# A change to a kernel

A Trainium2 kernel in raw Bass. Each change is traced through the code before it is run; then its result is given, and at the end why.

## The inputs

The reference program's inputs, by name, type and shape:

~~~text
x: float32 [16, 128, 128]
ctx_1024: float32 [16, 128, 128]
L0_xattn_Wq: float32 [128, 128]
L0_xattn_bq: float32 [128]
L0_xattn_Wk: float32 [128, 128]
L0_xattn_bk: float32 [128]
L0_xattn_Wv: float32 [128, 128]
L0_xattn_bv: float32 [128]
L0_xattn_Wo: float32 [128, 128]
L0_xattn_bo: float32 [128]
L0_ffn_router_w: float32 [128, 8]
L0_ffn_router_b: float32 [8]
L0_ffn_w1: float32 [8, 128, 1024]
L0_ffn_b1: float32 [8, 1024]
L0_ffn_w2: float32 [8, 512, 128]
L0_ffn_b2: float32 [8, 128]
~~~

## The kernel

This version passes the check below. Parts that the changes do not touch are left out, as marked.

~~~python
import concourse.bass as bass
from concourse import mybir
from contextlib import ExitStack
B = 16
S = 128
D = 128
HEADS = 16
HD = D // HEADS
E = 8
F = 512
PAIRS = B // 2
TOKENS = B * S
TILES = TOKENS // S + E - 1
TOKEN_COL, EXPERT_COL = 2 * D, 2 * D + 1
WIDTH = 2 * D + 2
NO_TOKEN = 2 * TOKENS
FIRST = 4
PARTS = 3
SLOTS = 6
ROWS = SLOTS * HD
DEPTH = 64
HALF = HEADS // 2
EPS = 1e-5
def xattn_ffn(nc, x, ctx_in, columns, row_vectors, w1, b1, w2, b2, out):
    f32, bf16, f16 = mybir.dt.float32, mybir.dt.bfloat16, mybir.dt.float16
    i32, u32 = mybir.dt.int32, mybir.dt.uint32
    ALU = mybir.AluOpType
    ACT = mybir.ActivationFunctionType
    X = mybir.AxisListType.X
    qk_dram = nc.dram_tensor("qk_stacked", (PAIRS, 2, ROWS, 2, HALF, 2 * S), bf16).ap()
    tiles_dram = nc.dram_tensor("tile_rows", (TILES * S, WIDTH), f32).ap()
    with ExitStack() as stack:
        def sb(name, shape, dt=f32):
            return stack.enter_context(nc.sbuf_tensor(name, shape, dt))
        def sem(name):
            return stack.enter_context(nc.semaphore(name))
        ident = sb("ident", [128, 128])
        ident_bf = sb("ident_bf", [128, 128], bf16)
# ... lines 39 to 42 left out
        number = sb("number", [128, E])
        token_no = sb("token_no", [128, 2], i32)
        empty = sb("empty", [128, WIDTH])
        eps = sb("eps", [128, 1])
        power = sb("power", [128, B])
        columns_sb = sb("columns_sb", [128, 4 * D + E + 3])
        wq_sb, wk_sb, wv_sb, wo_sb = (columns_sb[:, k * D:(k + 1) * D] for k in range(4))
# ... lines 50 to 73 left out
        rowmax = [sb(f"rowmax{u}", [128, HEADS]) for u in range(2)]
        maxres = [sb(f"maxres{u}", [128, HEADS]) for u in range(2)]
        maxparts = [sb(f"maxparts{u}", [128, 2, 8, HALF], bf16) for u in range(2)]
        maxT = [sb(f"maxT{u}", [128, S], bf16) for u in range(2)]
# ... lines 78 to 80 left out
        rsum = sb("rsum", [128, HEADS])
        att = sb("att", [128, HEADS, HD])
        attT = sb("attT", [128, S])
        rows = sb("rows", [128, 4, WIDTH])
        stats2 = sb("stats2", [128, 6])
        mv2 = [sb(f"mv2{u}", [128, 2]) for u in range(2)]
        var2 = [sb(f"var2{u}", [128, 1]) for u in range(2)]
        rstd2 = [sb(f"rstd2{u}", [128, 1]) for u in range(2)]
        x2T = sb("x2T", [128, S])
        logits = sb("logits", [128, 2, E])
        top = sb("top", [128, 2, 8])
        topi = sb("topi", [128, 2, 8], u32)
        onehot = sb("onehot", [128, 2, E], bf16)
        seen = sb("seen", [128, E], bf16)
        filled = sb("filled", [128, E])
        current = sb("current", [128, E])
        another = sb("another", [128, E])
        origin = sb("origin", [128, E])
        handed_out = sb("handed_out", [128, 1])
        counts = sb("counts", [128, 3 * E])
        short = sb("short", [128, E])
        one_more = sb("one_more", [128, E])
        current_now = sb("current_now", [128, E])
        jump = sb("jump", [128, E])
        added = [sb(f"added{k}", [128, 4 + E]) for k in range(4)]
        grown = sb("grown", [128, E])
        in_new = sb("in_new", [128, 2, E])
        place = sb("place", [128, 2, E])
        placef = sb("placef", [128, 2])
        zero = sb("zero", [128, 2], u32)
        placei = sb("placei", [128, 2], u32)
        place_at = sb("place_at", [128, 2], u32)
        numbers = [sb(f"numbers{q}", [128, 1], u32) for q in range(4)]
        expert = [sb(f"expert{q}", [1, 1], u32) for q in range(4)]
# ... lines 115 to 123 left out
        bank = [stack.enter_context(nc.psum_tensor(f"bank{n}", [128, 512], f32)) for n in range(8)]
# ... lines 125 to 134 left out
        a_mm, max_ok, maxparts_ok, maxT_mm, maxT_ok = (
            sem(n) for n in ("a_mm", "max_ok", "maxparts_ok", "maxT_mm", "maxT_ok"))
        b_mm, probs_ok, vpad_ok, pv_mm, oT_ok, o_mm, att_ok, attT_mm, attT_ok, wo_mm = (
            sem(n) for n in ("b_mm", "probs_ok", "vpad_ok", "pv_mm", "oT_ok", "o_mm", "att_ok",
                             "attT_mm", "attT_ok", "wo_mm"))
        x2_var, x2_rstd, x2n_ok, x2T_mm, x2T_ok, lg_mm, lg_read = (
            sem(n) for n in ("x2_var", "x2_rstd", "x2n_ok", "x2T_mm", "x2T_ok", "lg_mm", "lg_read"))
        onehot_ok, rank_mm, rank_read, counts_ok, jump_ok, routed, wo_read = (
            sem(n) for n in ("onehot_ok", "rank_mm", "rank_read", "counts_ok", "jump_ok", "routed", "wo_read"))
        tiles_empty = sem("tiles_empty")
        placed = [sem("placed0"), sem("placed1")]
        loaded = [sem(f"loaded{q}") for q in range(4)]
# ... lines 147 to 151 left out
        N_IN_FFN = 3 * E + 1
        def wait(eng, s, value):
            if isinstance(value, int) and value <= 0:
                return
            eng.wait_ge(s, value)
        def run_front(eng, ahead, step, depth=1, before_last=lambda: None):
            for k in range(depth):
                ahead(k, k % 2)
            for k in range(2):
                ahead(k + depth, (k + depth) % 2)
                step(k, k % 2, 0)
            with eng.Fori(1, PAIRS // 2 - 1) as i:
                for u in range(2):
                    ahead(2 * i + u + depth, (u + depth) % 2)
                    step(2 * i + u, u, i)
            for k in range(PAIRS - 2, PAIRS):
                if k + depth < PAIRS:
                    ahead(k + depth, (k + depth) % 2)
                if k == PAIRS - 1:
                    before_last()
                step(k, k % 2, k // 2)
        def slot(slot_fn, b):
            slot_fn(b, b // 2, b % 2, b // 2 % 2, 0 <= b < B, b + 1 < B, 1 <= b <= B, 2 <= b <= B + 1,
                    b % 2 == 0 and b >= 4)
        def run_slots(eng, slot_fn):
            for b in range(4):
                slot(slot_fn, b)
            with eng.Fori(1, B // 4 - 1) as i:
                for k in range(4):
                    slot_fn(4 * i + k, 2 * i + k // 2, k % 2, k // 2, True, True, True, True, k % 2 == 0)
            for b in range(B - 4, B + 3):
                slot(slot_fn, b)
        def run_tiles(eng, step_fn):
            def peeled(j):
                step_fn(j, j // 4, j % 4, lambda k: 0 <= j + k < TILES)
            for j in range(4):
                peeled(j)
            with eng.Fori(1, (TILES - 3) // 4) as i:
                for q in range(4):
                    step_fn(4 * i + q, i, q, lambda k: True)
            for j in range(4 * ((TILES - 3) // 4), TILES + 2):
                peeled(j)
# ... lines 194 to 198 left out
            def write_parts(pair, u):
                sp.wait_ge(parts_ok, 2 * pair + 2)
                dst = qk_dram[bass.ds(pair, 1), :, :, :, :, :].rearrange(
                    "o q (r d) p i t -> (d p i) (o q r) t", r=SLOTS)
                sp.dma_start(dst, parts[u][:, :, :]).then_inc(qk_out[u], 16)
            def load_qk(pair, c):
                for h in range(2):
                    src = qk_dram[bass.ds(pair, 1), :, :, h, :, :].rearrange("o q k i t -> k (o q) (i t)")
                    dst = qk[c][64 * h:64 * h + ROWS, :, :, :].rearrange("k q i t -> k q (i t)")
                    sp.dma_start(dst, src).then_inc(qk_in, 16)
            def load_expert(e):
                sp.dma_start(w1_sb[:, bass.ds(e * (2 * F), 2 * F)],
                             w1[bass.ds(e, 1), :, :].rearrange("o p f -> (o p) f")).then_inc(in_ffn, 16)
                sp.dma_start(w2_sb[:, bass.ds(e * F, F)].rearrange("p (c d) -> p c d", d=D),
                             w2[bass.ds(e, 1), :, :].rearrange("o (c p) d -> p (o c) d", p=128)
                             ).then_inc(in_ffn, 16)
                sp.dma_start(b1_sb[:, bass.ds(e * (2 * F), 2 * F)],
                             b1[bass.ds(e, 1), :].rearrange("o f -> (o f)").partition_broadcast(128)
                             ).then_inc(in_ffn, 16)
# ... lines 218 to 232 left out
            def slot_fn(b, p, u, c, now, nxt, prev, prev2, route):
                if now and u == 0 and not (isinstance(p, int) and p in (0, PAIRS - 1)):
                    sp.wait_ge(qk_in, 32 * (p + 1))
                    wait(sp, b_mm, 4 * b)
                    load_qk(p + 1, 1 - c)
                if now and u == 1:
                    load_expert(p)
                if isinstance(b, int) and b == B - 1:
                    sp.dma_start(b2_sb[:, :], b2.partition_broadcast(128)).then_inc(in_ffn, 16)
            run_slots(sp, slot_fn)
            def load_tile(j, q):
                sp.dma_start(got[q][:, :], tiles_dram[bass.ds(j * S, S), :]).then_inc(loaded[q], 16)
# ... lines 245 to 248 left out
            def step_fn(j, i, q, has):
                if has(3):
                    wait(sp, gotT_mm, j)
                    wait(sp, base_ok, j)
                    load_tile(j + 3, (q + 3) % 4)
            run_tiles(sp, step_fn)
        @block.gpsimd
        def _(pool):
# ... lines 257 to 291 left out
            for h in range(2):
                for a in range(PARTS):
# ... lines 294 to 297 left out
                    pool.drain()
            g.tensor_copy(ident_bf[:, :], ident[:, :]).then_inc(consts, 1)
            with pool.Fori(0, PAIRS // 2) as i:
                for u in range(2):
                    pair = 2 * i + u
                    pool.wait_ge(high_ok, pair + 1)
                    g.tensor_tensor(resid[u][:, :, :], qkf[u][:, :, :], parts[u][:, 0::SLOTS, :],
                                    ALU.subtract).then_inc(resid_ok, 1)
            pool.wait_ge(obias_ready, 1)
            pool.wait_ge(v_ok, PAIRS)
            def hand_out(p):
                pool.wait_ge(counts_ok, p - 1)
                g.tensor_tensor(short[:, :], counts[:, 2 * E:3 * E], filled[:, :], ALU.subtract)
                g.tensor_copy(current_now[:, :], current[:, :])
                pool.drain()
                g.tensor_scalar(one_more[:, :], short[:, :], 0.0, float(S), ALU.is_gt, ALU.mult)
                g.tensor_scalar(another[:, :], short[:, :], float(S), float(S), ALU.is_gt, ALU.mult)
                pool.drain()
                g.tensor_tensor(added[0][:, 4:], one_more[:, :], another[:, :], ALU.add)
                g.tensor_scalar(grown[:, :], short[:, :], 0.0, None, ALU.is_gt)
                pool.drain()
                g.tensor_tensor(added[1][:, 4:], added[0][:, 4:], added[0][:, 3:3 + E], ALU.add)
                g.tensor_tensor(filled[:, :], filled[:, :], added[0][:, 4:], ALU.add)
                pool.drain()
                g.tensor_tensor(added[2][:, 4:], added[1][:, 4:], added[1][:, 2:2 + E], ALU.add)
                g.tensor_tensor(origin[:, :], filled[:, :], current[:, :], ALU.add)
                pool.drain()
                g.tensor_tensor(added[3][:, 4:], added[2][:, 4:], added[2][:, 0:E], ALU.add)
                g.tensor_scalar(origin[:, :], origin[:, :], handed_out[:, 0:1], None, ALU.subtract)
                pool.drain()
                g.tensor_tensor(jump[:, :], added[3][:, 4:], origin[:, :], ALU.subtract).then_inc(jump_ok, 1)
                g.tensor_tensor(handed_out[:, :], handed_out[:, :], added[3][:, 3 + E:4 + E], ALU.add)
                pool.drain()
                g.tensor_tensor(grown[:, :], grown[:, :], jump[:, :], ALU.mult)
                pool.drain()
                g.tensor_tensor(current[:, :], current[:, :], grown[:, :], ALU.add)
            def scatter_rows(q, c):
                pool.wait_ge(routed, q + 1)
                g.tensor_tensor(place_at[:, :], placei[:, :], zero[:, :], ALU.add)
                pool.drain()
                for k in range(2):
                    g.indirect_dma_start(tiles_dram[:, :], bass.IndirectOffsetOnAxis(place_at[:, k:k + 1], 0),
                                         rows[:, 2 * c + k, :], None).then_inc(placed[k], 16)
            def slot_fn(b, p, u, c, now, nxt, prev, prev2, route):
                if nxt:
# ... lines 343 to 346 left out
                if now:
                    xb = xb_all[:, bass.ds(b, 1), :].rearrange("t o d -> t (o d)")
                    g.tensor_tensor(xb, xb, obias[:, :], ALU.add).then_inc(xb_ready, 1)
                if route:
                    hand_out(p)
                if prev:
                    w = 1 - u
                    row = rows[:, 2 * c if u else 2 * (1 - c) + 1, :]
                    pool.wait_ge(x2_var, b)
                    g.tensor_tensor(var2[w][:, :], mv2[w][:, 1:2], eps[:, :], ALU.add)
                    pool.drain()
                    g.tensor_tensor(rstd2[w][:, :], var2[w][:, :], power[:, 0:1], ALU.pow)
                    pool.drain()
                    g.tensor_scalar(row[:, D:2 * D], row[:, 0:D], mv2[w][:, 0:1], rstd2[w][:, 0:1],
                                    ALU.subtract, ALU.mult).then_inc(x2n_ok, 1)
                if route:
                    scatter_rows(p - 2, c)
            slot(slot_fn, -1)
# ... lines 365 to 367 left out
            def note_expert(j, i, q, used):
                pool.wait_ge(loaded[q], 16 * (i + 1))
                wait(pool, y_mm, used)
                g.tensor_tensor(expert[q][:, :], got[q][0:1, EXPERT_COL:WIDTH].bitcast(u32), zero[0:1, 0:1],
                                ALU.add).then_inc(expert_ok, 1)
            note_expert(0, 0, 0, 0)
            def step_fn(j, i, q, has):
                if has(1):
                    note_expert(j + 1, i + (q + 1) // 4, (q + 1) % 4, j - 2)
                if has(0):
# ... lines 378 to 384 left out
                    g.tensor_tensor(base[q][:, :], got[q][:, 0:D], b2_sb[:, bass.ds(e * D, D)],
                                    ALU.add).then_inc(base_ok, 1)
                elif has(-2):
                    pool.wait_ge(final_ok, j - 1)
# ... lines 389 to 397 left out
        def _(act):
# ... lines 399 to 403 left out
            def evac_T(pair, u):
                act.wait_ge(T_mm, pair + 1)
                wait(act, V_mm, pair - 1)
                a.copy(stagedT[u][:, :], bank[u][:, :]).then_inc(T_ok, 1)
            def evac_P(pair, u, half):
                act.wait_ge(P_mm, pair + 1)
                wait(act, resid_ok, pair - 1)
                a.activation(qkf[u][:, 0, :], bank[2 + u][:, 0:2 * S], ACT.Identity, bias=bq_sb[:, 0:1])
                a.activation(qkf[u][:, 1, :], bank[2 + u][:, 2 * S:4 * S], ACT.Identity,
                             bias=bk_sb[:, 0:1]).then_inc(qkf_ok, 1)
                act.wait_ge(qkf_ok, pair + 1)
                wait(act, qk_out[u], 16 * half)
                a.copy(parts[u][:, 0::SLOTS, :], qkf[u][:, :, :]).then_inc(high_ok, 1)
                act.wait_ge(V_mm, pair + 1)
                a.copy(v_all[:, bass.ds(2 * pair, 2), :].rearrange("k b d -> k (b d)"),
                       bank[4 + u][:, 0:2 * D]).then_inc(v_ok, 1)
            def slot_fn(b, p, u, c, now, nxt, prev, prev2, route):
                def exps(f):
                    act.wait_ge(b_mm, 4 * b + f + 1)
                    wait(act, pv_mm, 4 * b + f - 3)
                    a.activation(probsT[f][:, :], bank[2 + f % 2][:, :], ACT.Exp,
                                 scale=float(HD) ** -0.5).then_inc(probs_ok, 1)
# ... lines 426 to 428 left out
                if prev2:
                    act.wait_ge(x2T_mm, b - 1)
                    wait(act, lg_mm, b - 2)
                    a.copy(x2T[:, :], bank[7][:, 0:S]).then_inc(x2T_ok, 1)
                if prev:
                    act.wait_ge(attT_mm, b)
                    wait(act, wo_mm, b - 1)
                    a.copy(attT[:, :], bank[6][:, 0:S]).then_inc(attT_ok, 1)
                if nxt:
                    act.wait_ge(maxT_mm, b + 2)
                    a.copy(maxT[1 - u][:, :], bank[6][:, 0:S // 2].bitcast(bf16)).then_inc(maxT_ok, 1)
                if now:
                    act.wait_ge(pv_mm, 4 * b + 4)
                    wait(act, o_mm, b)
                    a.copy(oT[:, :], bank[4][:, :]).then_inc(oT_ok, 1)
            run_front(act, evac_T, evac_P, before_last=lambda: slot(slot_fn, -1))
            run_slots(act, slot_fn)
            def step_fn(j, i, q, has):
                u = q % 2
                if has(1):
                    act.wait_ge(gotT_mm, j + 2)
                    wait(act, h_mm, j)
                    a.copy(gotT[1 - u][:, :], bank[6][:, 0:S]).then_inc(gotT_ok, 1)
                if has(0):
                    act.wait_ge(gate_ok, j + 1)
                    wait(act, hid_ok, j - 1)
                    a.activation(sig[u][:, :], gate[u][:, :], ACT.Sigmoid).then_inc(sig_ok, 1)
                if has(-1):
                    act.wait_ge(hidT_mm, j)
                    wait(act, y_mm, j - 2)
                    a.copy(hidT[1 - u][:, :], bank[5 - u][:, :]).then_inc(hidT_ok, 1)
            act.wait_ge(gotT_mm, 1)
            a.copy(gotT[0][:, :], bank[6][:, 0:S]).then_inc(gotT_ok, 1)
            run_tiles(act, step_fn)
        @block.vector
        def _(dve):
# ... lines 465 to 474 left out
            dve.wait_ge(in_w, 32)
            v.tensor_scalar(bv_cols[:, :], ones[:, :], bv_sb[:, 0:1], None, ALU.mult).then_inc(bv_ready, 1)
            dve.wait_ge(in_ctx, 16)
            dve.wait_ge(x_rstd, 1)
            def stage(pair, u):
                wait(dve, T_mm, pair - 1)
                if isinstance(pair, int) and 2 * pair == FIRST:
                    dve.wait_ge(x_rstd, 2)
                for k in range(2):
                    b = bass.ds(2 * pair + k, 1)
                    v.tensor_scalar(staged[u][:, k, :], x_all[:, b, :].rearrange("t o d -> t (o d)"),
                                    mv1[:, b, 0:1].rearrange("t o d -> t (o d)"), rstd1[:, b],
                                    ALU.subtract, ALU.mult)
                v.tensor_copy(staged[u][:, 2:4, :], ctx_all[:, bass.ds(2 * pair, 2), :]).then_inc(staged_ok, 1)
            def split(pair, u, half):
                s = parts[u]
                dve.wait_ge(high_ok, pair + 1)
                dve.wait_ge(resid_ok, pair + 1)
                v.tensor_copy(s[:, 1::SLOTS, :], resid[u][:, :, :])
                v.tensor_copy(s[:, 3:5, :], s[:, 0:1, :].to_broadcast([128, 2, 2 * S]))
                v.tensor_copy(s[:, 8:12:3, :], s[:, 6:7, :].to_broadcast([128, 2, 2 * S]))
                dve.drain()
                v.tensor_tensor(s[:, 2:11:8, :], resid[u][:, :, :], s[:, 1::SLOTS, :], ALU.subtract
                                ).then_inc(parts_ok, 1)
                v.tensor_copy(s[:, 5:10:4, :], s[:, 1::SLOTS, :]).then_inc(parts_ok, 1)
            def slot_fn(b, p, u, c, now, nxt, prev, prev2, route):
                w = 1 - u
                def maxes(f):
                    dve.wait_ge(a_mm, 4 * b + f + 5)
                    v.tensor_reduce(rowmax[w][:, 4 * f:4 * f + 4],
                                    bank[f % 2][:, :].rearrange("t (j k) -> t j k", j=4), X, ALU.max
                                    ).then_inc(max_ok, 1)
                def take_ranks():
                    dve.wait_ge(rank_mm, p - 1)
                    v.tensor_copy(counts[:, :], bank[6][:, 0:3 * E]).then_inc(rank_read, 1)
                    dve.drain()
                    v.tensor_tensor(in_new[:, :, :], counts[:, 0:2 * E].rearrange("t (k e) -> t k e", k=2),
                                    filled[:, :].unsqueeze(1).to_broadcast([128, 2, E]), ALU.is_ge
                                    ).then_inc(counts_ok, 1)
                if nxt:
                    for f in range(4):
                        maxes(f)
                        if f == 1 and route:
                            take_ranks()
                if route and not nxt:
                    take_ranks()
                mp = maxparts[w]
                top_in = rowmax[w][:, :].rearrange("t (p i) -> t p i", p=2)
                res = maxres[w][:, :].rearrange("t (p i) -> t p i", p=2)
                o = bank[5][:, :].rearrange("t (h c) -> t h c", c=32)
                dve.drain()
                if nxt:
                    v.tensor_copy(mp[:, :, 0, :], top_in)
                if prev:
                    dve.wait_ge(o_mm, b)
                    v.reciprocal(rsum[:, :], o[:, :, HD])
                dve.drain()
                if nxt:
                    v.tensor_tensor(res, top_in, mp[:, :, 0, :], ALU.subtract)
                if prev:
                    wait(dve, attT_mm, b - 1)
                    v.tensor_tensor(att[:, :, :], o[:, :, 0:HD],
                                    rsum[:, :].unsqueeze(2).to_broadcast([128, HEADS, HD]),
                                    ALU.mult).then_inc(att_ok, 1)
                if nxt:
                    dve.drain()
                    v.tensor_copy(mp[:, :, 1, :], res)
                    dve.drain()
                    v.tensor_tensor(mp[:, :, 2, :], res, mp[:, :, 1, :], ALU.subtract).then_inc(maxparts_ok, 1)
                if prev:
                    if u == 1:
                        wait(dve, placed[0], 16 * (p - 1))
                        wait(dve, placed[1], 16 * (p - 1))
                    last_row = rows[:, 2 * c if u else 2 * (1 - c) + 1, :]
                    dve.wait_ge(wo_mm, b)
                    dve.wait_ge(xb_ready, b)
                    v.tensor_tensor(last_row[:, 0:D], bank[7][:, 0:D],
                                    xb_all[:, bass.ds(b - 1, 1), :].rearrange("t o d -> t (o d)"), ALU.add
                                    ).then_inc(wo_read, 1)
                    dve.drain()
                    v.bn_stats(stats2[:, :], last_row[:, 0:D])
                    dve.drain()
                    v.bn_aggr(mv2[w][:, :], stats2[:, :]).then_inc(x2_var, 1)
                if prev2:
                    dve.wait_ge(lg_mm, b - 1)
                    v.tensor_tensor(logits[:, u, :], bank[5][:, 0:E], rb_sb[:, :], ALU.add).then_inc(lg_read, 1)
                    if u == 1:
                        dve.drain()
                        for k in range(2):
                            v.max(top[:, k, :], logits[:, k, :])
                        dve.drain()
                        for k in range(2):
                            v.max_index(topi[:, k, :], top[:, k, :], logits[:, k, :])
                        dve.drain()
                        v.tensor_tensor(onehot[:, :, :], number[:, :].unsqueeze(1).to_broadcast([128, 2, E]),
                                        topi[:, :, 0:1].to_broadcast([128, 2, E]), ALU.is_equal
                                        ).then_inc(onehot_ok, 1)
                if route:
                    ranks = counts[:, 0:2 * E].rearrange("t (k e) -> t k e", k=2)
                    over_pair = lambda a: a[:, :].unsqueeze(1).to_broadcast([128, 2, E])
                    meta = rows[:, 2 * c:2 * c + 2, :]
                    v.tensor_tensor(seen[:, :], seen[:, :], onehot[:, 0, :], ALU.add)
                    v.tensor_copy(meta[:, :, TOKEN_COL:EXPERT_COL].bitcast(u32), token_no[:, :].unsqueeze(2))
                    v.tensor_copy(meta[:, :, EXPERT_COL:WIDTH].bitcast(u32), topi[:, :, 0:1])
                    dve.wait_ge(jump_ok, p - 1)
                    v.tensor_tensor(place[:, :, :], ranks, over_pair(current_now), ALU.add)
                    dve.drain()
                    v.tensor_tensor(in_new[:, :, :], in_new[:, :, :], over_pair(jump), ALU.mult)
                    v.tensor_tensor(seen[:, :], seen[:, :], onehot[:, 1, :], ALU.add)
                    v.tensor_scalar(token_no[:, :], token_no[:, :], 2 * S, None, ALU.add)
                    dve.drain()
                    v.tensor_tensor(place[:, :, :], place[:, :, :], in_new[:, :, :], ALU.add)
                    dve.drain()
                    v.tensor_tensor(place[:, :, :], place[:, :, :], onehot[:, :, :], ALU.mult)
                    dve.drain()
                    v.tensor_reduce(placef[:, :], place[:, :, :], X, ALU.add)
                    dve.drain()
                    v.tensor_copy(placei[:, :], placef[:, :]).then_inc(routed, 1)
            run_front(dve, stage, split, depth=2, before_last=lambda: slot(slot_fn, -1))
            dve.wait_ge(obias_mm, 1)
            v.tensor_tensor(obias[:, :], bank[6][:, 0:D], bo_sb[:, :], ALU.add).then_inc(obias_ready, 1)
            run_slots(dve, slot_fn)
            dve.wait_ge(in_ffn, 16 * N_IN_FFN)
            dve.wait_ge(expert_ok, 1)
            def step_fn(j, i, q, has):
                u = q % 2
                if has(0):
                    e = dve.value_load(expert[q][0:1, 0:1].bitcast(i32), min_val=0, max_val=E - 1)
                    dve.wait_ge(h_mm, j + 1)
                    v.tensor_tensor(gate[u][:, :], bank[1 + 2 * u][:, :],
                                    b1_sb[:, bass.ds(e * (2 * F) + F, F)], ALU.add).then_inc(gate_ok, 1)
                    v.tensor_tensor(up[u][:, :], bank[2 * u][:, :],
                                    b1_sb[:, bass.ds(e * (2 * F), F)], ALU.add).then_inc(up_ok, 1)
                if has(-2):
                    k = (q - 2) % 4
                    dve.wait_ge(y_mm, j - 1)
                    dve.wait_ge(base_ok, j - 1)
                    v.tensor_tensor(final[k][:, :], bank[7][:, 0:D], base[k][:, :], ALU.add).then_inc(final_ok, 1)
                if has(0):
                    if has(1):
# ... lines 615 to 617 left out
                    wait(dve, hidT_mm, j - 1)
                    v.tensor_tensor(hid[u][:, :], up[u][:, :], sig[u][:, :], ALU.mult).then_inc(hid_ok, 1)
            run_tiles(dve, step_fn)
        @block.tensor
        def _(pe):
# ... lines 623 to 625 left out
            def transposes(pair, u):
                pe.wait_ge(staged_ok, pair + 1)
                wait(pe, T_ok, pair - 1)
                for k in range(4):
                    last = t.transpose(bank[u][:, k * S:(k + 1) * S], staged[u][:, k, :], ident[:, :])
                last.then_inc(T_mm, 1)
            def project(pair, u, half):
                pe.wait_ge(T_ok, pair + 1)
                wait(pe, qkf_ok, pair - 1)
                t.matmul(bank[2 + u][:, 0:2 * S], wq_sb[:, :], stagedT[u][:, 0:2 * S], start=True, stop=True)
                t.matmul(bank[2 + u][:, 2 * S:4 * S], wk_sb[:, :], stagedT[u][:, 2 * S:4 * S],
                         start=True, stop=True).then_inc(P_mm, 1)
                wait(pe, v_ok, pair - 1)
                for k in range(2):
                    last = t.matmul(bank[4 + u][:, k * D:(k + 1) * D], stagedT[u][:, (2 + k) * S:(3 + k) * S],
                                    wv_sb[:, :], start=True, stop=True)
                last.then_inc(V_mm, 1)
            def slot_fn(b, p, u, c, now, nxt, prev, prev2, route):
# ... lines 644 to 646 left out
                def scores_for_max(f):
                    if f == 0 and u == 1:
                        pe.wait_ge(qk_in, 32 * (p + 2))
                    wait(pe, max_ok, 4 * b + f + 3)
                    lo = 64 * (f // 2)
                    for j in range(4):
                        i = 4 * (f % 2) + j
                        last = t.matmul(bank[f % 2][:, j * S:(j + 1) * S], next_qk[lo:lo + DEPTH, 0, i, :],
                                        next_qk[lo:lo + DEPTH, 1, i, :], start=True, stop=True)
                    last.then_inc(a_mm, 1)
                def scores_T(f):
                    if f == 0:
                        pe.wait_ge(maxT_ok, b + 1)
                    wait(pe, probs_ok, 4 * b + f - 1)
                    lo = 64 * (f // 2)
                    for j in range(4):
                        i = 4 * (f % 2) + j
                        dst = bank[2 + f % 2][:, j * S:(j + 1) * S]
                        t.matmul(dst, this_qk[lo:lo + DEPTH, 1, i, :], this_qk[lo:lo + DEPTH, 0, i, :],
                                 start=True, stop=False)
                        last = t.matmul(dst, pick[:, 4 * f + j:4 * f + j + 1].to_broadcast([128, S]), maxT[u][:, :],
                                        start=False, stop=True)
                    last.then_inc(b_mm, 1)
                def times_v(f):
                    pe.wait_ge(probs_ok, 4 * b + f + 1)
                    if f == 0:
                        pe.wait_ge(vpad_ok, b + 1)
                    for j in range(4):
                        last = t.matmul(bank[4][32 * j:32 * j + 32, f * S:(f + 1) * S], vpad[u][:, 4 * f + j, :],
                                        probsT[f][:, j * S:(j + 1) * S], start=True, stop=True)
                    last.then_inc(pv_mm, 1)
                def back_to_queries():
                    pe.wait_ge(oT_ok, b)
                    wait(pe, lg_read, b - 2)
                    for f in range(4):
                        last = t.transpose(bank[5][:, f * S:(f + 1) * S], oT[:, f * S:(f + 1) * S], ident[:, :])
                    last.then_inc(o_mm, 1)
                def ranks():
                    pe.wait_ge(onehot_ok, p - 1)
                    r = bank[6]
                    t.matmul(r[:, 0:E], below[:, :], onehot[:, 0, :], start=True, stop=False)
                    t.matmul(r[:, 0:E], ones_bf[:, :], seen[:, :], start=False, stop=True)
                    t.matmul(r[:, E:2 * E], below[:, :], onehot[:, 1, :], start=True, stop=False)
                    t.matmul(r[:, E:2 * E], ones_bf[:, :], onehot[:, 0, :], start=False, stop=False)
                    t.matmul(r[:, E:2 * E], ones_bf[:, :], seen[:, :], start=False, stop=True)
                    for k in range(2):
                        t.matmul(r[:, 2 * E:3 * E], ones_bf[:, :], onehot[:, k, :], start=(k == 0), stop=False)
                    t.matmul(r[:, 2 * E:3 * E], ones_bf[:, :], seen[:, :], start=False, stop=True
                             ).then_inc(rank_mm, 1)
                if now:
                    scores_T(0)
                if nxt:
                    scores_for_max(0)
                if route:
                    ranks()
                if now:
                    scores_T(1)
                if nxt:
# ... lines 705 to 712 left out
                    scores_for_max(3)
                if now:
                    times_v(0)
                    scores_T(3)
                    times_v(1)
                if prev2:
                    pe.wait_ge(x2n_ok, b - 1)
                    wait(pe, wo_read, b - 1)
                    t.transpose(bank[7][:, 0:S], rows[:, 2 * (1 - c) + u, D:2 * D], ident[:, :]).then_inc(x2T_mm, 1)
                if now:
                    times_v(2)
                if prev:
                    pe.wait_ge(att_ok, b)
                    if route:
                        pe.wait_ge(rank_read, p - 1)
                    t.transpose(bank[6][:, 0:S], att[:, :, :].rearrange("t h c -> t (h c)"),
                                ident[:, :]).then_inc(attT_mm, 1)
                if prev2:
                    pe.wait_ge(x2T_ok, b - 1)
                    if not prev:
                        pe.wait_ge(lg_read, b - 2)
                    t.matmul(bank[5][:, 0:E], x2T[:, :], rw_sb[:, :], start=True, stop=True).then_inc(lg_mm, 1)
                if now:
                    times_v(3)
                if prev:
                    pe.wait_ge(attT_ok, b)
                    t.matmul(bank[7][:, 0:D], attT[:, :], wo_sb[:, :], start=True, stop=True).then_inc(wo_mm, 1)
                if nxt:
                    pe.wait_ge(maxparts_ok, b + 2)
                    t.transpose(bank[6][:, 0:S // 2].bitcast(bf16), maxparts[w][:, :, :, :].rearrange(
                        "t p a i -> t (p a i)"), ident_bf[:, :]).then_inc(maxT_mm, 1)
            def first_scores():
                pe.wait_ge(T_ok, PAIRS)
                pe.wait_ge(consts, 2)
                slot(slot_fn, -1)
            run_front(pe, transposes, project, before_last=first_scores)
            pe.wait_ge(maxT_ok, 1)
            pe.wait_ge(bv_ready, 1)
            t.matmul(bank[6][:, 0:D], bv_cols[:, :], wo_sb[:, :], start=True, stop=True).then_inc(obias_mm, 1)
            pe.wait_ge(qkf_ok, PAIRS)
            pe.wait_ge(v_ok, PAIRS)
# ... lines 754 to 756 left out
            def tile_T(j, q, i):
                pe.wait_ge(loaded[q], 16 * (i + 1))
                t.transpose(bank[6][:, 0:S], got[q][:, D:2 * D], ident[:, :]).then_inc(gotT_mm, 1)
# ... lines 760 to 790 left out
def kernel(x, ctx_1024, L0_xattn_Wq, L0_xattn_bq, L0_xattn_Wk, L0_xattn_bk, L0_xattn_Wv, L0_xattn_bv,
# ... lines 792 to 809 left out
    args = [nc.dram_tensor(n, a.shape, mybir.dt.from_np(a.dtype), kind="ExternalInput").ap()
            for n, a in arrays.items()]
    out = nc.dram_tensor("out", (TOKENS, D), mybir.dt.float32, kind="ExternalOutput").ap()
# ... lines 813 to 816 left out
~~~

## The check

Each version is built for the chip and then run in the instruction-level simulator with its race detector on. The run must end, and the outputs must be finite and agree with the reference within bounds. A version can fail by a data race, a semaphore race, a deadlock, NaN or inf, wrong values, a read of memory that it has not written, or a refusal by the build. The simulator fills memory that was never written with NaN and refuses most reads of bytes that still belong to an earlier tile.

## Change 1, to the kernel above

~~~diff
--- before.py
+++ after.py
@@ -100,15 +100,12 @@
         counts = sb("counts", [128, 3 * E])
         short = sb("short", [128, E])
         one_more = sb("one_more", [128, E])
-        current_now = sb("current_now", [128, E])
         jump = sb("jump", [128, E])
         added = [sb(f"added{k}", [128, 4 + E]) for k in range(4)]
         grown = sb("grown", [128, E])
         in_new = sb("in_new", [128, 2, E])
         place = sb("place", [128, 2, E])
-        placef = sb("placef", [128, 2])
         zero = sb("zero", [128, 2], u32)
-        placei = sb("placei", [128, 2], u32)
         place_at = sb("place_at", [128, 2], u32)
         numbers = [sb(f"numbers{q}", [128, 1], u32) for q in range(4)]
         expert = [sb(f"expert{q}", [1, 1], u32) for q in range(4)]
@@ -139,8 +136,8 @@
                              "attT_mm", "attT_ok", "wo_mm"))
         x2_var, x2_rstd, x2n_ok, x2T_mm, x2T_ok, lg_mm, lg_read = (
             sem(n) for n in ("x2_var", "x2_rstd", "x2n_ok", "x2T_mm", "x2T_ok", "lg_mm", "lg_read"))
-        onehot_ok, rank_mm, rank_read, counts_ok, jump_ok, routed, wo_read = (
-            sem(n) for n in ("onehot_ok", "rank_mm", "rank_read", "counts_ok", "jump_ok", "routed", "wo_read"))
+        onehot_ok, rank_mm, rank_read, meta_ok, wo_read = (
+            sem(n) for n in ("onehot_ok", "rank_mm", "rank_read", "meta_ok", "wo_read"))
         tiles_empty = sem("tiles_empty")
         placed = [sem("placed0"), sem("placed1")]
         loaded = [sem(f"loaded{q}") for q in range(4)]
@@ -306,13 +303,17 @@
             pool.wait_ge(obias_ready, 1)
             pool.wait_ge(v_ok, PAIRS)
             def hand_out(p):
-                pool.wait_ge(counts_ok, p - 1)
+                ranks = counts[:, 0:2 * E].rearrange("t (k e) -> t k e", k=2)
+                over_pair = lambda a: a[:, :].unsqueeze(1).to_broadcast([128, 2, E])
+                pool.wait_ge(rank_read, p - 1)
                 g.tensor_tensor(short[:, :], counts[:, 2 * E:3 * E], filled[:, :], ALU.subtract)
-                g.tensor_copy(current_now[:, :], current[:, :])
+                g.tensor_tensor(in_new[:, :, :], ranks, over_pair(filled), ALU.subtract)
+                g.tensor_tensor(place[:, :, :], ranks, over_pair(current), ALU.add)
                 pool.drain()
                 g.tensor_scalar(one_more[:, :], short[:, :], 0.0, float(S), ALU.is_gt, ALU.mult)
                 g.tensor_scalar(another[:, :], short[:, :], float(S), float(S), ALU.is_gt, ALU.mult)
                 pool.drain()
+                g.tensor_scalar(in_new[:, :, :], in_new[:, :, :], 0.0, None, ALU.is_ge)
                 g.tensor_tensor(added[0][:, 4:], one_more[:, :], another[:, :], ALU.add)
                 g.tensor_scalar(grown[:, :], short[:, :], 0.0, None, ALU.is_gt)
                 pool.drain()
@@ -325,15 +326,24 @@
                 g.tensor_tensor(added[3][:, 4:], added[2][:, 4:], added[2][:, 0:E], ALU.add)
                 g.tensor_scalar(origin[:, :], origin[:, :], handed_out[:, 0:1], None, ALU.subtract)
                 pool.drain()
-                g.tensor_tensor(jump[:, :], added[3][:, 4:], origin[:, :], ALU.subtract).then_inc(jump_ok, 1)
+                g.tensor_tensor(jump[:, :], added[3][:, 4:], origin[:, :], ALU.subtract)
                 g.tensor_tensor(handed_out[:, :], handed_out[:, :], added[3][:, 3 + E:4 + E], ALU.add)
                 pool.drain()
+                g.tensor_tensor(in_new[:, :, :], in_new[:, :, :], over_pair(jump), ALU.mult)
                 g.tensor_tensor(grown[:, :], grown[:, :], jump[:, :], ALU.mult)
                 pool.drain()
+                g.tensor_tensor(place[:, :, :], place[:, :, :], in_new[:, :, :], ALU.add)
                 g.tensor_tensor(current[:, :], current[:, :], grown[:, :], ALU.add)
+                pool.drain()
+                g.tensor_tensor(place[:, :, :], place[:, :, :], onehot[:, :, :], ALU.mult)
+                for n in (4, 2, 1):
+                    pool.drain()
+                    if n == 1:
+                        pool.wait_ge(meta_ok, p - 1)
+                    g.tensor_tensor(place[:, :, 0:n], place[:, :, 0:n], place[:, :, n:2 * n], ALU.add)
             def scatter_rows(q, c):
-                pool.wait_ge(routed, q + 1)
-                g.tensor_tensor(place_at[:, :], placei[:, :], zero[:, :], ALU.add)
+                pool.drain()
+                g.tensor_copy(place_at[:, :].unsqueeze(2), place[:, :, 0:1])
                 pool.drain()
                 for k in range(2):
                     g.indirect_dma_start(tiles_dram[:, :], bass.IndirectOffsetOnAxis(place_at[:, k:k + 1], 0),
@@ -351,14 +361,10 @@
                     hand_out(p)
                 if prev:
                     w = 1 - u
-                    row = rows[:, 2 * c if u else 2 * (1 - c) + 1, :]
                     pool.wait_ge(x2_var, b)
                     g.tensor_tensor(var2[w][:, :], mv2[w][:, 1:2], eps[:, :], ALU.add)
                     pool.drain()
-                    g.tensor_tensor(rstd2[w][:, :], var2[w][:, :], power[:, 0:1], ALU.pow)
-                    pool.drain()
-                    g.tensor_scalar(row[:, D:2 * D], row[:, 0:D], mv2[w][:, 0:1], rstd2[w][:, 0:1],
-                                    ALU.subtract, ALU.mult).then_inc(x2n_ok, 1)
+                    g.tensor_tensor(rstd2[w][:, :], var2[w][:, :], power[:, 0:1], ALU.pow).then_inc(x2_rstd, 1)
                 if route:
                     scatter_rows(p - 2, c)
             slot(slot_fn, -1)
@@ -436,7 +442,7 @@
                     a.copy(attT[:, :], bank[6][:, 0:S]).then_inc(attT_ok, 1)
                 if nxt:
                     act.wait_ge(maxT_mm, b + 2)
-                    a.copy(maxT[1 - u][:, :], bank[6][:, 0:S // 2].bitcast(bf16)).then_inc(maxT_ok, 1)
+                    a.copy(maxT[1 - u][:, :], bank[7][:, 0:S // 2].bitcast(bf16)).then_inc(maxT_ok, 1)
                 if now:
                     act.wait_ge(pv_mm, 4 * b + 4)
                     wait(act, o_mm, b)
@@ -504,92 +510,83 @@
                     v.tensor_reduce(rowmax[w][:, 4 * f:4 * f + 4],
                                     bank[f % 2][:, :].rearrange("t (j k) -> t j k", j=4), X, ALU.max
                                     ).then_inc(max_ok, 1)
-                def take_ranks():
-                    dve.wait_ge(rank_mm, p - 1)
-                    v.tensor_copy(counts[:, :], bank[6][:, 0:3 * E]).then_inc(rank_read, 1)
+                if nxt:
+                    maxes(0)
+                    maxes(1)
+                if prev:
+                    dve.wait_ge(o_mm, b)
+                    o = bank[5][:, :].rearrange("t (h c) -> t h c", c=32)
+                    v.reciprocal(rsum[:, :], o[:, :, HD])
+                if prev2:
+                    dve.wait_ge(x2_rstd, b - 1)
+                    row = rows[:, 2 * (1 - c) + u, :]
+                    v.tensor_scalar(row[:, D:2 * D], row[:, 0:D], mv2[u][:, 0:1], rstd2[u][:, 0:1],
+                                    ALU.subtract, ALU.mult).then_inc(x2n_ok, 1)
+                if prev:
                     dve.drain()
-                    v.tensor_tensor(in_new[:, :, :], counts[:, 0:2 * E].rearrange("t (k e) -> t k e", k=2),
-                                    filled[:, :].unsqueeze(1).to_broadcast([128, 2, E]), ALU.is_ge
-                                    ).then_inc(counts_ok, 1)
-                if nxt:
-                    for f in range(4):
-                        maxes(f)
-                        if f == 1 and route:
-                            take_ranks()
-                if route and not nxt:
-                    take_ranks()
-                mp = maxparts[w]
-                top_in = rowmax[w][:, :].rearrange("t (p i) -> t p i", p=2)
-                res = maxres[w][:, :].rearrange("t (p i) -> t p i", p=2)
-                o = bank[5][:, :].rearrange("t (h c) -> t h c", c=32)
-                dve.drain()
-                if nxt:
-                    v.tensor_copy(mp[:, :, 0, :], top_in)
-                if prev:
-                    dve.wait_ge(o_mm, b)
-                    v.reciprocal(rsum[:, :], o[:, :, HD])
-                dve.drain()
-                if nxt:
-                    v.tensor_tensor(res, top_in, mp[:, :, 0, :], ALU.subtract)
-                if prev:
                     wait(dve, attT_mm, b - 1)
                     v.tensor_tensor(att[:, :, :], o[:, :, 0:HD],
                                     rsum[:, :].unsqueeze(2).to_broadcast([128, HEADS, HD]),
                                     ALU.mult).then_inc(att_ok, 1)
                 if nxt:
-                    dve.drain()
+                    maxes(2)
+                    maxes(3)
+                if route:
+                    dve.wait_ge(rank_mm, p - 1)
+                    v.tensor_copy(counts[:, :], bank[6][:, 0:3 * E]).then_inc(rank_read, 1)
+                mp = maxparts[w]
+                top_in = rowmax[w][:, :].rearrange("t (p i) -> t p i", p=2)
+                res = maxres[w][:, :].rearrange("t (p i) -> t p i", p=2)
+                meta = rows[:, 2 * c:2 * c + 2, :]
+                dve.drain()
+                if nxt:
+                    v.tensor_copy(mp[:, :, 0, :], top_in)
+                if route:
+                    v.tensor_tensor(seen[:, :], seen[:, :], onehot[:, 0, :], ALU.add)
+                dve.drain()
+                if nxt:
+                    v.tensor_tensor(res, top_in, mp[:, :, 0, :], ALU.subtract)
+                if route:
+                    v.tensor_tensor(seen[:, :], seen[:, :], onehot[:, 1, :], ALU.add)
+                    v.tensor_copy(meta[:, :, TOKEN_COL:EXPERT_COL].bitcast(u32), token_no[:, :].unsqueeze(2))
+                dve.drain()
+                if nxt:
                     v.tensor_copy(mp[:, :, 1, :], res)
+                if route:
+                    v.tensor_copy(meta[:, :, EXPERT_COL:WIDTH].bitcast(u32), topi[:, :, 0:1]).then_inc(meta_ok, 1)
+                    v.tensor_scalar(token_no[:, :], token_no[:, :], 2 * S, None, ALU.add)
+                if nxt:
                     dve.drain()
                     v.tensor_tensor(mp[:, :, 2, :], res, mp[:, :, 1, :], ALU.subtract).then_inc(maxparts_ok, 1)
                 if prev:
+                    last_row = rows[:, 2 * c if u else 2 * (1 - c) + 1, :]
                     if u == 1:
                         wait(dve, placed[0], 16 * (p - 1))
-                        wait(dve, placed[1], 16 * (p - 1))
-                    last_row = rows[:, 2 * c if u else 2 * (1 - c) + 1, :]
                     dve.wait_ge(wo_mm, b)
                     dve.wait_ge(xb_ready, b)
-                    v.tensor_tensor(last_row[:, 0:D], bank[7][:, 0:D],
+                    v.tensor_tensor(last_row[:, 0:D], bank[6][:, 0:D],
                                     xb_all[:, bass.ds(b - 1, 1), :].rearrange("t o d -> t (o d)"), ALU.add
                                     ).then_inc(wo_read, 1)
-                    dve.drain()
-                    v.bn_stats(stats2[:, :], last_row[:, 0:D])
-                    dve.drain()
-                    v.bn_aggr(mv2[w][:, :], stats2[:, :]).then_inc(x2_var, 1)
                 if prev2:
                     dve.wait_ge(lg_mm, b - 1)
                     v.tensor_tensor(logits[:, u, :], bank[5][:, 0:E], rb_sb[:, :], ALU.add).then_inc(lg_read, 1)
-                    if u == 1:
-                        dve.drain()
-                        for k in range(2):
-                            v.max(top[:, k, :], logits[:, k, :])
-                        dve.drain()
-                        for k in range(2):
-                            v.max_index(topi[:, k, :], top[:, k, :], logits[:, k, :])
-                        dve.drain()
-                        v.tensor_tensor(onehot[:, :, :], number[:, :].unsqueeze(1).to_broadcast([128, 2, E]),
-                                        topi[:, :, 0:1].to_broadcast([128, 2, E]), ALU.is_equal
-                                        ).then_inc(onehot_ok, 1)
-                if route:
-                    ranks = counts[:, 0:2 * E].rearrange("t (k e) -> t k e", k=2)
-                    over_pair = lambda a: a[:, :].unsqueeze(1).to_broadcast([128, 2, E])
-                    meta = rows[:, 2 * c:2 * c + 2, :]
-                    v.tensor_tensor(seen[:, :], seen[:, :], onehot[:, 0, :], ALU.add)
-                    v.tensor_copy(meta[:, :, TOKEN_COL:EXPERT_COL].bitcast(u32), token_no[:, :].unsqueeze(2))
-                    v.tensor_copy(meta[:, :, EXPERT_COL:WIDTH].bitcast(u32), topi[:, :, 0:1])
-                    dve.wait_ge(jump_ok, p - 1)
-                    v.tensor_tensor(place[:, :, :], ranks, over_pair(current_now), ALU.add)
+                dve.drain()
+                if prev:
+                    v.bn_stats(stats2[:, :], last_row[:, 0:D])
+                if prev2 and u == 1:
+                    for k in range(2):
+                        v.max(top[:, k, :], logits[:, k, :])
+                dve.drain()
+                if prev:
+                    v.bn_aggr(mv2[w][:, :], stats2[:, :]).then_inc(x2_var, 1)
+                if prev2 and u == 1:
+                    for k in range(2):
+                        v.max_index(topi[:, k, :], top[:, k, :], logits[:, k, :])
                     dve.drain()
-                    v.tensor_tensor(in_new[:, :, :], in_new[:, :, :], over_pair(jump), ALU.mult)
-                    v.tensor_tensor(seen[:, :], seen[:, :], onehot[:, 1, :], ALU.add)
-                    v.tensor_scalar(token_no[:, :], token_no[:, :], 2 * S, None, ALU.add)
-                    dve.drain()
-                    v.tensor_tensor(place[:, :, :], place[:, :, :], in_new[:, :, :], ALU.add)
-                    dve.drain()
-                    v.tensor_tensor(place[:, :, :], place[:, :, :], onehot[:, :, :], ALU.mult)
-                    dve.drain()
-                    v.tensor_reduce(placef[:, :], place[:, :, :], X, ALU.add)
-                    dve.drain()
-                    v.tensor_copy(placei[:, :], placef[:, :]).then_inc(routed, 1)
+                    wait(dve, placed[1], 16 * (p - 1))
+                    v.tensor_tensor(onehot[:, :, :], number[:, :].unsqueeze(1).to_broadcast([128, 2, E]),
+                                    topi[:, :, 0:1].to_broadcast([128, 2, E]), ALU.is_equal
+                                    ).then_inc(onehot_ok, 1)
             run_front(dve, stage, split, depth=2, before_last=lambda: slot(slot_fn, -1))
             dve.wait_ge(obias_mm, 1)
             v.tensor_tensor(obias[:, :], bank[6][:, 0:D], bo_sb[:, :], ALU.add).then_inc(obias_ready, 1)
@@ -683,6 +680,8 @@
                     last.then_inc(o_mm, 1)
                 def ranks():
                     pe.wait_ge(onehot_ok, p - 1)
+                    if prev:
+                        pe.wait_ge(wo_read, b - 1)
                     r = bank[6]
                     t.matmul(r[:, 0:E], below[:, :], onehot[:, 0, :], start=True, stop=False)
                     t.matmul(r[:, 0:E], ones_bf[:, :], seen[:, :], start=False, stop=True)
@@ -697,32 +696,33 @@
                     scores_T(0)
                 if nxt:
                     scores_for_max(0)
+                if now:
+                    scores_T(1)
+                if nxt:
+                    scores_for_max(1)
+                if prev:
+                    back_to_queries()
+                if nxt:
+                    scores_for_max(2)
+                if now:
+                    scores_T(2)
+                if nxt:
+                    scores_for_max(3)
+                if now:
+                    times_v(0)
                 if route:
                     ranks()
                 if now:
-                    scores_T(1)
-                if nxt:
-                    scores_for_max(1)
-                if prev:
-                    back_to_queries()
-                if nxt:
-                    scores_for_max(2)
-                if now:
-                    scores_T(2)
-                if nxt:
-                    scores_for_max(3)
-                if now:
-                    times_v(0)
                     scores_T(3)
                     times_v(1)
                 if prev2:
                     pe.wait_ge(x2n_ok, b - 1)
+                    t.transpose(bank[7][:, 0:S], rows[:, 2 * (1 - c) + u, D:2 * D], ident[:, :]).then_inc(x2T_mm, 1)
+                if now:
+                    times_v(2)
+                if prev:
+                    pe.wait_ge(att_ok, b)
                     wait(pe, wo_read, b - 1)
-                    t.transpose(bank[7][:, 0:S], rows[:, 2 * (1 - c) + u, D:2 * D], ident[:, :]).then_inc(x2T_mm, 1)
-                if now:
-                    times_v(2)
-                if prev:
-                    pe.wait_ge(att_ok, b)
                     if route:
                         pe.wait_ge(rank_read, p - 1)
                     t.transpose(bank[6][:, 0:S], att[:, :, :].rearrange("t h c -> t (h c)"),
@@ -732,15 +732,15 @@
                     if not prev:
                         pe.wait_ge(lg_read, b - 2)
                     t.matmul(bank[5][:, 0:E], x2T[:, :], rw_sb[:, :], start=True, stop=True).then_inc(lg_mm, 1)
+                if nxt:
+                    pe.wait_ge(maxparts_ok, b + 2)
+                    t.transpose(bank[7][:, 0:S // 2].bitcast(bf16), maxparts[w][:, :, :, :].rearrange(
+                        "t p a i -> t (p a i)"), ident_bf[:, :]).then_inc(maxT_mm, 1)
                 if now:
                     times_v(3)
                 if prev:
                     pe.wait_ge(attT_ok, b)
-                    t.matmul(bank[7][:, 0:D], attT[:, :], wo_sb[:, :], start=True, stop=True).then_inc(wo_mm, 1)
-                if nxt:
-                    pe.wait_ge(maxparts_ok, b + 2)
-                    t.transpose(bank[6][:, 0:S // 2].bitcast(bf16), maxparts[w][:, :, :, :].rearrange(
-                        "t p a i -> t (p a i)"), ident_bf[:, :]).then_inc(maxT_mm, 1)
+                    t.matmul(bank[6][:, 0:D], attT[:, :], wo_sb[:, :], start=True, stop=True).then_inc(wo_mm, 1)
             def first_scores():
                 pe.wait_ge(T_ok, PAIRS)
                 pe.wait_ge(consts, 2)
~~~

### Trace

1. Diff, in order.
 - Buffers: `current_now`, `placef` and `placei` go.
 - Semaphores: `counts_ok`, `jump_ok` and `routed` go; `meta_ok` is new. `x2_rstd`, already declared, gains an increment and a wait.
 - Pool `hand_out`: takes over the arithmetic on `in_new` and `place`, with a halving sum and a wait on `meta_ok`.
 - `scatter_rows`: fills `place_at` by a copy from `place[:, :, 0:1]`.
 - Pool `slot_fn`: stops at `rstd2`; the normalised row moves to DVE.
 - ACT: `maxT` reads bank 7.
 - DVE `slot_fn`: reordered; the sum is read from bank 6; the `placed[1]` wait moves to before `onehot`.
 - PE: `ranks` moves after `times_v(0)` with a `wo_read` wait; maxT goes to bank 7 before `times_v(3)`; wo goes to bank 6; the `wo_read` wait moves from x2T to attT.

2. Pool arithmetic. Old: place = ranks + current_now + (ranks >= filled)·jump, masked by onehot and summed. New: the first group subtracts the old `filled` and adds the old `current`. `filled` changes two drains later and `current` near the end. `in_new` becomes `is_ge 0` after a drain, is multiplied by `jump` after the drain that follows `jump`, and is added after another. The mask follows a drain, then n = 4, 2, 1 fold 8 columns into column 0, each fold after a drain. `place[:, :, 0:1]` and `place_at.unsqueeze(2)` are both [128,2,1]. The indices are whole numbers below TILES·S = 23·128 = 2944, exact in fp32 and in the cast to u32. All operands are SBUF and partition-aligned, so GpSimd's lack of PSUM access is not touched.

3. Inputs to `hand_out`. Slot 4 has p=2: it waits `rank_read` >= 1, and DVE's copy to `counts` in slot 4 supplies that. `onehot` was written in slot 3; PE waited `onehot_ok` 1, DVE waited `rank_mm` 1, so `rank_read` covers it. Middle: slot 8, p=4, value 3. Last: slot 18, p=9, value 8; routes at 4,6,...,18 number eight. Counts agree.

4. Can DVE overwrite `onehot` or `counts` while Pool reads? Slot 5 writes `onehot` after `wait(dve, placed[1], 16 * (p - 1))` = 16. That is the slot 4 scatter, issued after `hand_out(2)` finished. Slot 17 (p=8) waits 112, seven scatters, slots 4 to 16. `counts` is rewritten only in the next even slot, behind that same wait. Closed, the last trip included.

5. `rows` against the scatters. Slot 4 sends rows 0 and 1, pair 0.
 - Row 0 columns 0:D are next written in slot 5 after `wait(dve, placed[0], 16 * (p - 1))` = 16.
 - Row 1 columns 0:D are next written in slot 6 (u=0, c=1, index 2·0+1 = 1). The `placed[1]` wait was met in slot 5.
 - Normalised columns: row 0 in slot 6, row 1 in slot 7, both later than those waits.
 - Meta: rows 0 and 1 again in slot 8.
 At the end, slot 18 writes meta of rows 2 and 3, last sent in slot 14 as scatter 6; slot 15 waited 96 on both. Closed.

6. Does the scatter see finished rows? `meta_ok` is on the EXPERT_COL copy; the TOKEN_COL copy stands before a drain. Pair 0's last normalised row is written in slot 3, with many drains before slot 4's `meta_ok`. `pool.wait_ge(meta_ok, p - 1)` is 1 in slot 4 and 8 in slot 18. Closed by that wait.

7. Is `place_at` rewritten while an indirect DMA still needs it? From slot 6 to slot 16, DVE's waits on both `placed` in the odd slot before reach Pool through `onehot_ok`, `rank_mm` and `rank_read`. In slot 17 `prev` is false (17 > 16), so only `placed[1]` is waited. The DMA is SWDGE: the Trainium skill's page on DMA says Q7 code on GpSimd computes the descriptors, so indices are consumed as descriptors are generated; `hand_out` with its drains stands between. The old slot 17 had neither wait, so exposure shrinks. Some residual doubt stays, since the skill does not state when the index bytes are last read.

8. Normalised row. Pool increments `x2_rstd` once per slot 1..16. DVE in slot b waits b-1: slot 2 waits 1, slot 9 waits 8, slot 17 waits 16. Slot b-1 wrote `mv2[w]` with w = 1-(b-1)%2 = u of slot b, so `mv2[u]` and `rstd2[u]` are the right halves. `rows[:, 2 * (1 - c) + u, :]` is batch b-2, the row PE transposes. `rstd2[w]` is overwritten by Pool in slot b after `x2_var` b, which DVE raises after its slot b-1 read. The row was completed before `x2_var`. Closed.

9. Bank 7: x2T, then maxT. In slot b PE waits `x2T_ok` b-1 before lg and so before maxT. The next x2T, slot b+1, follows `scores_T(0)`'s `maxT_ok` b+2. Slot 15 waits 16, raised by slot 14, the last `nxt`; slots 16 and 17 have only x2T, each guarded by `x2T_ok`. Slot 0's maxT is behind `maxT_ok` 1. ACT reads bank 7 to match.

10. Bank 6: ranks, attT, wo. Slot 4 ranks wait `wo_read` 3; attT waits `rank_read` 1; wo waits `attT_ok` 4. Odd slots have no ranks: attT waits `wo_read` b-1 itself. Slot 1's attT follows `att_ok` 1, which DVE raises after reading obias from bank 6. Slot 18 has no `prev`: `onehot_ok` 8 comes from slot 17, after DVE's slot 16 read of wo. No bank overlap is found. Tile transposes come after `loaded`, though the lines joining this to the final scatter are left out.

11. Bank 5: lg follows `att_ok` b, or in slot 17 `lg_read` 15, raised in slot 16. `back_to_queries` waits `lg_read` b-2. Unchanged protection holds.

12. Could the new order make a cycle? DVE now stops at `o_mm` b before maxes(2). PE reaches `back_to_queries` after scores_for_max(1), needing only maxes up to slot b-1 and `oT_ok` b from ACT's slot b-1. DVE then needs `x2_rstd` b-1: Pool slot b-1, which needs `x2_var` b-1 from DVE slot b-1. PE's max(2) needs maxes(0), already done. Ranks need DVE's slot b-1 `onehot_ok`, which needs the scatter of slot b-2. DVE's `rank_mm` wait follows maxes(3); PE issues max(3) before ranks. PE's maxT needs `maxparts_ok`, after `rank_mm`, already issued. ACT copies x2T, attT, maxT, oT in the order PE makes them; oT needs times_v(3), after maxT. Pool in slot b raises `xb_ready` before `hand_out`, and `hand_out` needs only `rank_read` and `meta_ok`, both before DVE's `wo_mm` wait. Exps and vpad lines are left out; the Pool point that matters has not moved later. No cycle is seen.

13. DVE neighbours. `rsum` to att: a drain stands between. mp part 0, res, part 1 and part 2 each have a drain. `seen` is added in two drained phases after `rank_mm`. `token_no` is read, drained, then raised. last_row, bn_stats and bn_aggr, and logits, max, max_index and onehot, are each separated by drains. Closed.

14. Weighing: no fault follows from the printed lines. The riskiest new access is Pool's read of `onehot` against DVE's next write, closed by `wait(dve, placed[1], 16 * (p - 1))`. The remaining doubt is step 7 and unseen lines. The forecast is a pass.

Verdict before the run: it passes the check (chance of passing: 88 in 100).

### Result

The version passed the check.

## Why change 1 passed

A near version failed with a data race:

~~~text
RaceCondition: Single-core race (core 0)
READ(place) without proper synchronization with prior op WRITE(place) which is Pool instruction #330, but this READ is only synchronized with Pool instructions through #329.
Prior Instruction I-795 :  PL TensorTensor wait:S[meta_ok]>=8 out=[dt.float32@place_set:[[16, 128], [8, 2]]] in=[dt.float32@place_set:[[16, 128], [8, 2]], dt.float32@place_set+1:[[16, 128], [8, 2]]] op=AluOpType.add 
Current Instruction I-796 :  PL TensorCopy out=[dt.uint32@place_at_set:[[2, 128], [1, 2]]] in=[dt.float32@place_set:[[16, 128], [8, 2]]] 
~~~

From that version to this one (the hunks that bear on the fault; 4 others are left out):

~~~diff
--- before.py
+++ after.py
@@ -343,4 +343,5 @@
                     g.tensor_tensor(place[:, :, 0:n], place[:, :, 0:n], place[:, :, n:2 * n], ALU.add)
             def scatter_rows(q, c):
+                pool.drain()
                 g.tensor_copy(place_at[:, :].unsqueeze(2), place[:, :, 0:1])
                 pool.drain()
~~~

The easiest place to break is the hand-over from `hand_out` to `scatter_rows`, now Pool to Pool. The last fold writes `place[:, :, 0:1]`, and `g.tensor_copy(place_at[:, :].unsqueeze(2), place[:, :, 0:1])` reads it. The `pool.drain()` that opens `scatter_rows` orders the two. Before the change, `pool.wait_ge(routed, q + 1)` ordered the DVE result ahead of the Pool read.

The near version lacks that drain. Its message names the two instructions: I-795, an add on `place` waiting `meta_ok` >= 8, and I-796, the TensorCopy to `place_at`, synchronized only through Pool #329 while the write is #330. The wait is `p - 1`, so p = 9 and the slot is 18.

In route slots 4 to 16 `prev` is true, and the drain between `var2` and `rstd2` falls between fold and copy. In slot 18 `prev` is false, so nothing stands there.

The deciding rule comes from the message: a Pool read of an earlier Pool write needs synchronization, program order not being enough. Both accesses cover 128 partitions from the same start, so each core reads its own partitions; what the near version would do on a chip is not run. The four other differing hunks are not printed; the heading of the diff sets them aside as not bearing on the fault.

The trace in hindsight. The forecast was right, but no step names the deciding line. Step 2 checks the drains around the folds and the shapes of the copy, and passes over the `pool.drain()` before it; step 14 ranks the `onehot` read as riskiest instead.

Step 2 is false at "`filled` changes two drains later": the old `filled` is read in the first group and updated in the fourth, three drains later. The safety conclusion stands. Step 12 is incomplete at "needing only maxes up to slot b-1 and `oT_ok` b": on the way PE also waits for `maxT_ok` b+1, `probs_ok` up to 4b, `lg_read` b-2 and, in odd slots with `nxt`, `qk_in` 32 * (p + 2), all raised by work of slot b-1 at the latest, so no cycle follows from them.

The other slot, semaphore and row counts recompute correctly. Step 7's doubt about `place_at` in slot 18 raised no report in the simulator; the chip is not settled by that. Step 12 rested partly on the left-out exps and vpad lines, and step 10 on the left-out join to the tiles; the run ended without a hang.

To carry over. When a change moves a result from another engine onto Pool, look for the drain between its last Pool write and the Pool read that replaced a semaphore wait. Check the peeled last slot, where a conditional block that happened to hold a drain is skipped.
